# A change to a kernel

A Trainium2 kernel in raw Bass. Each change is traced through the code before it is run; then its result is given, and at the end why.

## The inputs

From the reference program:

~~~python
kernel_name = 'mk_seq_preln_d4_jaxref_r8_82fd76'
~~~

The reference program's inputs, by name, type and shape:

~~~text
L0_attn_x: float32 [2, 1024, 256]
L0_attn_Wq: float32 [256, 256]
L0_attn_bq: float32 [256]
L0_attn_Wk: float32 [256, 256]
L0_attn_bk: float32 [256]
L0_attn_Wv: float32 [256, 256]
L0_attn_bv: float32 [256]
L0_attn_Wo: float32 [256, 256]
L0_attn_bo: float32 [256]
L0_ffn_in_gamma: float32 [256]
L0_ffn_in_beta: float32 [256]
L0_ffn_agg_w: float32 [256, 256]
L0_ffn_agg_b: float32 [256]
L0_ffn_pn_gamma: float32 [256]
L0_ffn_pn_beta: float32 [256]
L0_ffn_d1_w: float32 [256, 1024]
L0_ffn_d1_b: float32 [1024]
L0_ffn_d2_w: float32 [1024, 256]
L0_ffn_d2_b: float32 [256]
L0_ffn_bc_w: float32 [256, 256]
L0_ffn_bc_b: float32 [256]
L0_ffn_gate_w: float32 [256, 256]
L0_ffn_gate_b: float32 [256]
L0_ffn_out_gamma: float32 [256]
L0_ffn_out_beta: float32 [256]
L1_attn_Wq: bfloat16 [4, 256, 256]
L1_attn_bq: bfloat16 [4, 256]
L1_attn_Wk: bfloat16 [4, 256, 256]
L1_attn_bk: bfloat16 [4, 256]
L1_attn_Wv: bfloat16 [4, 256, 256]
L1_attn_bv: bfloat16 [4, 256]
L1_attn_Wo: bfloat16 [4, 256, 256]
L1_attn_bo: bfloat16 [4, 256]
L1_ffn_w_norm: float32 [256]
L1_ffn_w_router: float32 [256, 32]
L1_ffn_w_gate: float32 [32, 256, 176]
L1_ffn_w_up: float32 [32, 256, 176]
L1_ffn_w_down: float32 [32, 176, 256]
L1_ffn_sw_gate: float32 [256, 704]
L1_ffn_sw_up: float32 [256, 704]
L1_ffn_sw_down: float32 [704, 256]
L1_ffn_w_shared_gate: float32 [256, 1]
L2_attn_ln_w: float32 [256]
L2_attn_ln_b: float32 [256]
L2_attn_in_proj_w: float32 [1288, 256]
L2_attn_dt_bias: float32 [8]
L2_attn_A_log: float32 [8]
L2_attn_Dp: float32 [8]
L2_attn_norm_w: float32 [512]
L2_attn_out_proj_w: float32 [256, 512]
L2_attn_fc1_w: float32 [1024, 256]
L2_attn_fc1_b: float32 [1024]
L2_attn_fc2_w: float32 [256, 1024]
L2_attn_fc2_b: float32 [256]
L2_ffn_gate_w: float32 [8, 256]
L2_ffn_expert_gate: float32 [8, 176, 256]
L2_ffn_expert_up: float32 [8, 176, 256]
L2_ffn_expert_down: float32 [8, 256, 176]
L2_ffn_shared_gate: float32 [352, 256]
L2_ffn_shared_up: float32 [352, 256]
L2_ffn_shared_down: float32 [256, 352]
L3_attn_w_qkvz: float32 [8192, 256]
L3_attn_w_ba: float32 [64, 256]
L3_attn_conv_w: float32 [6144, 1, 4]
L3_attn_A_log: float32 [32]
L3_attn_dt_bias: float32 [32]
L3_attn_norm_weight: float32 [64]
L3_attn_w_out: float32 [256, 2048]
L3_ffn_w_gate_up: float32 [2048, 256]
L3_ffn_w_proj: float32 [256, 1024]
~~~

## The kernel

This version passes the check below. Parts that the changes do not touch are left out, as marked.

~~~python
import numpy as np
from contextlib import ExitStack
import concourse.bass as bass
from concourse import mybir
FIRST_STAGE, LAST_STAGE = 0, 7
F32 = mybir.dt.float32
BF16 = mybir.dt.bfloat16
I32 = mybir.dt.int32
U32 = mybir.dt.uint32
ALU = mybir.AluOpType
ACT = mybir.ActivationFunctionType
AX = mybir.AxisListType
P = 128
B, S, H = 2, 1024, 256
# ... lines 15 to 17 left out
BANK = 512
# ... lines 19 to 21 left out
        sb = lambda name, shape, dt=F32: es.enter_context(nc.sbuf_tensor(name, shape, dt))
        self.x = sb("x_resid", [P, NT, H])
        self.h = sb("h_norm", [P, NT, H])
        self.hT = sb("h_normT", [P, KC, T])
# ... lines 26 to 28 left out
        self.ps = es.enter_context(nc.psum_tensor("ps", [P, 8, BANK], F32))
class Phase:
    def __init__(self, core, tag):
        self.core, self.nc, self.tag, self.es, self.sems = core, core.nc, tag, ExitStack(), []
# ... lines 33 to 41 left out
    def sb(self, name, shape, dt=F32):
        return self.es.enter_context(self.nc.sbuf_tensor(f"{self.tag}_{name}", shape, dt))
# ... lines 44 to 125 left out
    nc, ps, hT, dram = core.nc, core.ps, core.hT, core.dram
# ... lines 127 to 130 left out
        wo = ph.sb("wo", [P, HF0, PA0, H])
        cos, sin = ph.sb("cos", [P, S]), ph.sb("sin", [P, S])
        strip, pick = ph.sb("strip", [P, P]), ph.sb("pick", [P, HF0 * PA0, P])
        identb, pickb = ph.sb("identb", [P, P], BF16), ph.sb("pickb", [P, HF0 * PA0, P], BF16)
# ... lines 135 to 203 left out
            def project(n):
                f, i, c = pairs[n]
                bank = 2 * (n % 4) if f == 0 else 6
                if f == 0 and n >= 4:
                    pe.wait_ge(rotd, 2 * (n - 4) + 2)
                if f == 1:
                    pe.wait_ge(rotd, 2 * n)
                pe.wait_ge(wload1 if f else wload0, 16)
                for s in range(2):
                    for k in range(KC):
                        last = pe.matmul(ps[:, bank + s, :], wqk[:, f, k, 2 * c + s, :], hT[:, k, i * BANK:(i + 1) * BANK],
                                         start=(k == 0), stop=(k == KC - 1))
                last.then_inc(proj, 1)
# ... lines 217 to 285 left out
            def values(n):
                w, kt = rounds[n]
                f, b, qb, p = windows[w]
                c0 = first_col(w, kt)
                if kt == 0 and w >= 2:
                    pe.wait_ge(o_norm, w - 1)
                for s in range(4):
                    if s % 2 == 0:
                        pe.wait_ge(probs, 2 * n + s // 2 + 1)
                    head = 8 * f + 2 * s + p
                    last = pe.matmul(ps[strips(s), 6 + w % 2, c0:BANK], v[:, b * NQ + kt, head * VS:head * VS + VW],
                                     prob[:, (2 * n + s // 2) % 3, s % 2, c0:BANK], start=(kt == 0), stop=(kt == last_kt(w)),
                                     tile_position=(0, VW * s))
                    if s % 2:
                        last.then_inc(pv_done, 1)
# ... lines 301 to 370 left out
            def values(n):
                dve.wait_ge(vproj, n + 1)
                if n == 0:
                    dve.wait_ge(const2, 16 * 4)
                d = v[:, 2 * n:2 * n + 2, 0:NH0 * VS].rearrange("p t (h d) -> p t h d", d=VS)[:, :, :, 0:D0]
                for j in range(2):
                    last = dve.tensor_tensor(d[:, j], ps[:, 6 + n % 2, j * H:(j + 1) * H].rearrange("p (h d) -> p h d", d=D0),
                                             bv[:].rearrange("p (h d) -> p h d", d=D0), ALU.add)
                last.then_inc(v_done, 1)
# ... lines 380 to 411 left out
    wo = np.zeros((P, HF0, PA0, H), np.float32)
# ... lines 413 to 415 left out
        rows = slice(f * P, (f + 1) * P)
        for c, (w, bias) in enumerate((("Wq", "bq"), ("Wk", "bk"))):
# ... lines 418 to 447 left out
def thought0(core):
    nc, ps, hT, dram = core.nc, core.ps, core.hT, core.dram
    with Phase(core, "f0") as ph:
# ... lines 451 to 457 left out
        gate = ph.sb("gate", [P, NT, H])
        th, cen, sq, t = (ph.sb(n, [P, KC, B]) for n in ("th", "cen", "sq", "t"))
# ... lines 460 to 469 left out
        HALF = NT // B
        ON_POOL = 5
        chain = ps[:, 4, :]
        SUM, VAR, LIN = chain[:, 0:B], ps[:, 5, 0:B], ps[:, 6, 0:MC0 * B].rearrange("p (m b) -> p m b", b=B)
# ... lines 474 to 667 left out
    nc, ps, hT, dram = core.nc, core.ps, core.hT, core.dram
    with Phase(core, "a1") as ph:
        w16, b16 = ph.sb("w16", [P, LAYERS1 + 1, 4, KC, H], BF16), ph.sb("b16", [P, LAYERS1 + 1, 4, KC], BF16)
        w, bias = ph.sb("w", [P, 4, KC, H]), ph.sb("bias", [P, 4, KC])
# ... lines 672 to 676 left out
        nmax, nbias, rs, rinv = (ph.sb(n, [P, 2]) for n in ("nmax", "nbias", "rs", "rinv"))
# ... lines 678 to 854 left out
EG = 4
# ... lines 856 to 870 left out
    ps, hT = core.ps, core.hT
    for b, tb in enumerate(blocks):
# ... lines 873 to 897 left out
def route1(core, rows_in, wv, gidx, sgu, sd, sgate, wgu, wd):
    nc, ps, hT, dram, x1 = core.nc, core.ps, core.hT, core.dram, core.h
    with Phase(core, "r1") as ph:
        wn, wr = ph.sb("wn", [P, H]), ph.sb("wr", [P, KC, E1 + 1])
        before, base = ph.sb("before", [P, P]), ph.sb("base", [P, E1])
# ... lines 903 to 923 left out
        HALF = NT // 2
# ... lines 925 to 1080 left out
    nc, ps, dram = core.nc, core.ps, core.dram
# ... lines 1082 to 1167 left out
    nc, ps = core.nc, core.ps
# ... lines 1169 to 1221 left out
    gate, up = (g(n).reshape(E1 // EG, EG, KC, P, F1).transpose(0, 3, 1, 2, 4) for n in ("w_gate", "w_up"))
# ... lines 1223 to 1244 left out
    nc, ps, dram, h = core.nc, core.ps, core.dram, core.h
# ... lines 1246 to 1302 left out
    nc, ps, hT, dram = core.nc, core.ps, core.hT, core.dram
    with Phase(core, "c2") as ph:
        wtok, wz = ph.sb("wtok", [P, KC, TOKW2]), ph.sb("wz", [P, KC, DI2])
# ... lines 1306 to 1312 left out
        upto, after = ph.sb("upto", [P, P]), ph.sb("after", [P, P])
        identb, notyet = ph.sb("identb", [P, P], BF16), ph.sb("notyet", [P, 4, P], BF16)
# ... lines 1315 to 1317 left out
        gate = ph.sb("gate", [P, 2, DI2])
        dseg, dec = ph.sb("dseg", [P, 2, NH2, P]), ph.sb("dec", [P, 2, NH2, P])
# ... lines 1320 to 1322 left out
        sq = core.h[:, 0:2 * DI2 // H, :].rearrange("p (a t) n -> p a (t n)", a=2)
# ... lines 1324 to 1574 left out
    nc, ps, hT, dram = core.nc, core.ps, core.hT, core.dram
# ... lines 1576 to 1650 left out
    nc, ps, hT, dram = core.nc, core.ps, core.hT, core.dram
# ... lines 1652 to 1795 left out
    gate = np.concatenate([g("shared_gate"), g("expert_gate").reshape(-1, H)]).T
# ... lines 1797 to 1808 left out
NH3, DK3, CH3 = 32, 64, 64
PAIRS3 = NH3 // 2
TAPS3 = 4
NC3 = S // CH3
HALF = CH3
GC3 = NC3 // 2
UNITS3 = PAIRS3 * B
LV3 = 2
DB3 = CH3 >> LV3
DB2 = 2 * DB3
UPTO, AFTER, SUM, BLK = (slice(i * P, (i + 1) * P) for i in range(4))
LE, I64, NOTYET = (slice(4 * P + i * HALF, 4 * P + (i + 1) * HALF) for i in range(3))
MLO = slice(NOTYET.stop, NOTYET.stop + DB2)
EYE3 = slice(MLO.stop, MLO.stop + DB3 * DB3)
SIDE3 = slice(EYE3.stop, EYE3.stop + 2)
EPSO = slice(SIDE3.stop, SIDE3.stop + 1)
# ... lines 1825 to 1827 left out
        ct = outer.sb("const", [P, NCONST3])
# ... lines 1829 to 1833 left out
    nc, ps, hT, dram = core.nc, core.ps, core.hT, core.dram
# ... lines 1835 to 1839 left out
        flat = lambda v: v[:].rearrange("p b i c -> p (b i c)")
# ... lines 1841 to 1907 left out
def heads3(core, ct, beta, gl, eg, egr, gcs):
    nc, ps, hT, dram = core.nc, core.ps, core.hT, core.dram
    with Phase(core, "h3") as ph:
        w, wz, wo = ph.sb("w", [P, KC, 3, P]), ph.sb("wz", [P, KC, P]), ph.sb("wo", [P, H])
        cw, nw = ph.sb("cw", [P, PAIRS3, 3, TAPS3]), ph.sb("nw", [P, 1])
        identb, notyet = ph.sb("identb", [P, P], BF16), ph.sb("notyet", [P, GC3, HALF], BF16)
        compact = lambda name: ph.sb(name, [P, NC3, HALF])
        raw = ph.sb("raw", [P, 3, S])
        cv = ph.sb("cv", [P, 3, S])
        zs = ph.sb("zs", [P, 2, S])
        qsq = ph.sb("qsq", [P, 2, S])
        ka = [ph.sb(f"ka{n}", [P, NC3, 2, HALF]) for n in range(2)]
# ... lines 1920 to 1931 stand in the diff
        xm, xmT = wc_flat[:, 0:2 * DIAG], wc_flat[:, 2 * DIAG:4 * DIAG]
        tmp = ph.sb("tmp", [P, DIAG // 4])
        grid = lambda v: v.rearrange("p (i c) -> p i c", c=DB3)
        names = ("load", "wload", "wzload", "woload", "const", "proj", "ev", "pz", "zv", "cvd", "gmd", "trk", "trv", "ksqd", "own", "ssed",
                 "sqvr", "bepd", "kdd", "kev", "vev", "seg", "decd", "dbd", "egp", "egx", "qed", "qsqd", "kk", "ntd", "atd",
                 "ncd", "nqd", "ndd", "sub", "xdd", "nx", "yd", "y4d", "xy", "xd", "tt", "xtx", "uwp", "wd", "ud", "wk", "mtd", "ptd",
                 "sp", "sd", "loc", "op", "od", "sqod", "sqa", "msp", "lnd", "rsd", "rz", "ond", "yp", "xa")
        (load, wload, wzload, woload, const, proj, ev, pz, zv, cv_d, gm_d, trk, trv, ksq_d, own, sse_d,
         sqv_r, bep_d, kd_d, k_ev, v_ev, seg, dec_d, db_d, eg_p, egx, qe_d, qsq_d, kk, nt_d, at_d,
# ... lines 1941 to 1949 stand in the diff
        half = lambda g: slice(BANK * g, BANK * (g + 1))
        quarter = lambda r: slice(32 * r, 32 * r + 32)
        side = lambda r: slice(32 * (r % 2), 32 * (r % 2) + 32)
        cross = lambda h, c: (h + c) % 2
        mask = lambda m: ct[:, m].unsqueeze(1).broadcast_to([P, GC3, HALF])
        flat = lambda v: v.rearrange("p c n -> p (c n)")
        parted = lambda v: v.rearrange("p (j a) n -> p a j n", a=2)
# ... lines 1957 to 1963 stand in the diff
        by_parity = lambda v: each(v).unsqueeze(3).broadcast_to([P, 2, GC3, HALF])
        tap = lambda pr, kind, n: cw[:, at(pr), kind, n:n + 1].rearrange("p o n -> p (o n)")
        QSCALE = DK3 * 1e-3
# ... lines 1967 to 1980 left out
        def _(sp):
# ... lines 1982 to 1985 left out
            def load_wo(pr):
                sp.dma_start(wo[:], dram["d3_wo"][at(pr)].rearrange("o p n -> (o p) n")).then_inc(woload, 16)
# ... lines 1988 to 1992 left out
            def step(t, u, f, p):
                n, pr, b = u
                if b == 0 and p:
# ... lines 1996 to 2006 stand in the diff
            def gates(f):
                n, pr, b = f
                pool.wait_ge(sub, SUBS * n)
                for g in range(2):
                    pool.tensor_tensor(gm[:, grp(g), :], mask(LE), per_chunk(scal(gl, pr, b)[:, grp(g)]), ALU.mult).then_inc(gm_d, 1)
            def scaled(f):
                n, pr, b = f
                for g in range(2):
                    pool.wait_ge(bep_d, n + 1)
                    pool.wait_ge(dec_d, 2 * n + 2)
                    pool.tensor_tensor(dec[:, grp(g), :], dec[:, grp(g), :], per_chunk(bep[:, grp(g)]), ALU.mult).then_inc(db_d, 1)
# ... lines 2018 to 2024 stand in the diff
                n = f[0]
                c = Chain(pool, sub, SUBS * n)
                eye = ct[:, EYE3]
# ... lines 2028 to 2055 left out
            def start(f, p):
# ... lines 2057 to 2060 left out
                for g in range(2):
                    pool.tensor_tensor(gm[:, grp(g), :], mask(LE), per_chunk(scal(gl, f[1], f[2])[:, grp(g)]), ALU.mult).then_inc(gm_d, 1)
# ... lines 2063 to 2080 stand in the diff
            run(pool, start, step, end)
        @block.tensor
        def _(pe):
            pe.wait_ge(const, 3)
            def hold(sem, value):
                pe.wait_ge(sem, value)
                pe.nop(nofuse=True)
            def pair(out, lhsT, rhs, start=True, stop=True):
# ... lines 2089 to 2114 stand in the diff
                for c in range(NC3):
                    for h in range(2):
                        to = cross(h, c)
                        last = pe.matmul(ps[rows(to), B3 + c % 2, c // 2 * HALF:(c // 2 + 1) * HALF], cv[rows(h), kind, c * CH3:(c + 1) * CH3],
                                         ct[rows(h), I64], start=True, stop=True, tile_position=(64 * h, 64 * to))
                return last
            def turn_keys(f):
# ... lines 2122 to 2139 stand in the diff
                for g in range(2):
                    pe.matmul(ps[:, A3 + g, :], ct[:, SUM], flat(gm[:, grp(g), :]), start=True, stop=True).then_inc(eg_p, 1)
            def key_products(f, g):
                for c in range(GC3 * g, GC3 * (g + 1)):
                    for h in range(2):
                        to = cross(h, c)
                        last = pe.matmul(ps[rows(to), KK[g] + c % 2, c % GC3 // 2 * P:(c % GC3 // 2 + 1) * P], cv[rows(h), 0, c * CH3:(c + 1) * CH3],
                                         cv[rows(h), 0:2, c * CH3:(c + 1) * CH3], start=True, stop=True, tile_position=(64 * h, 64 * to))
                last.then_inc(kk, 1)
            def mean_square(t):
# ... lines 2150 to 2242 stand in the diff
                        for h in range(2):
                            to = cross(h, c)
# ... lines 2245 to 2273 stand in the diff
                    if c < NC3 - 1:
                        for h in range(2):
# ... lines 2276 to 2290 left out
                def across(c):
# ... lines 2292 to 2299 left out
                    for h in range(2):
                        last = pe.matmul(res(h, c), st[rows(h), c, :], pT[rows(h), c, :], start=False, stop=True,
                                         tile_position=(64 * h, 64 * (1 - h)))
# ... lines 2303 to 2305 left out
                for c in range(NC3):
                    if c >= 1:
# ... lines 2308 to 2321 stand in the diff
            act.wait_ge(load, 32)
            def projected(p, m):
# ... lines 2324 to 2338 stand in the diff
                act.activation(flat(ksq[:]), ps[:, B3:B3 + 2, :].rearrange("p a n -> p (a n)"), ACT.Square).then_inc(ksq_d, 1)
            def root_logs(f):
                act.wait_ge(sse_d, f[0] + 1)
                act.activation(sqv[:], sse[:], ACT.Ln).then_inc(sqv_r, 1)
            def roots(f):
                n = f[0]
                act.wait_ge(sqv_r, 2 * n + 1)
                act.activation(sqv[:], sqv[:], ACT.Exp, scale=0.5).then_inc(sqv_r, 1)
# ... lines 2347 to 2438 stand in the diff
                chunks = lambda v, a: v.rearrange("p (j a n) -> p a j n", a=2, n=CH3)[:, a]
                for a in range(2):
                    act.wait_ge(o_p, NC3 * n + NC3 - 1 + a)
# ... lines 2442 to 2451 left out
        def _(dve):
            LINKS = 3
            dve.wait_ge(load, 32)
            def convolve(p, e):
                n, pr, b = p
                kind, back = e // 3, e % 3 + 1
# ... lines 2458 to 2464 stand in the diff
                n, pr, b = f
# ... lines 2466 to 2476 left out
            def values(f):
                n, pr, b = f
                dve.wait_ge(trv, n + 1)
                dve.wait_ge(sqv_r, 2 * n + 2)
                dve.tensor_tensor(parted(vk[:, b, :, 0, :]), turned(B3), by_parity(sqv[:]), ALU.mult).then_inc(v_ev, 1)
            def decayed(f, g):
                n, pr, b = f
# ... lines 2484 to 2494 stand in the diff
                halves = nq.rearrange("p (i x c) -> p i x c", x=2, c=DB3)
# ... lines 2496 to 2498 left out
            def scatter(f, k):
                dve.wait_ge(sub, SUBS * (f[0] + 1))
                dve.transpose(blocks(xx[:, k]), (xm, xmT)[k]).then_inc(xd_d, 1)
            def gate(t):
                n = t[0]
                for g in range(2):
                    dve.wait_ge(rz, 2 * n + g + 1)
                    dve.wait_ge(sqo_d, 2 * n + 2)
                    dve.scalar_tensor_tensor(out=o[:, half(g)], in0=o[:, half(g)], scalar=nw[:, 0:1], in1=flat(rs[:, grp(g), :]),
                                             op0=ALU.mult, op1=ALU.mult).then_inc(on_d, 1)
            def add(t, k):
# ... lines 2510 to 2555 stand in the diff
                        last = dve.tensor_copy(st[:, 1, :], ps[:, D3, 0:HALF])
                    else:
# ... lines 2558 to 2572 stand in the diff
                    add(t, k)
# ... lines 2574 to 2583 stand in the diff
    c = np.zeros((P, NCONST3), np.float32)
# ... lines 2585 to 2612 left out
        self.core = core
# ... lines 2614 to 2616 left out
        self.scale = ph.sb("t3_scale", [P, WQ3 // GRP3], BF16)
        self.loaded, self.cast, self.own, self.ready = (ph.sem(f"t3_{n}") for n in ("loaded", "cast", "own", "ready"))
        self.kept = ph.sem("t3_kept")
        core.t3_q = core.nc.dram_tensor("t3_q", [P, W3], BF16).ap()
# ... lines 2621 to 2634 left out
        raw, w, hi, lo, mean, scale, thr = self.raw, self.w, self.hi, self.lo, self.mean, self.scale, self.thr
# ... lines 2636 to 2662 left out
    nc, ps = core.nc, core.ps
# ... lines 2664 to 2667 left out
        identb = ph.sb("identb", [P, P], BF16)
# ... lines 2669 to 2717 left out
    nc, ps = core.nc, core.ps
    NTB = T // BANK
    with Phase(core, "g3") as ph:
        silu, hid, sq = ph.sb("silu", [P, 3, BANK]), ph.sb("hid", [P, 2, MC3, BANK]), ph.sb("sq", [P, 2, MC3, BANK])
# ... lines 2722 to 2803 left out
    rows = lambda w: w.reshape(-1, P, w.shape[1]).transpose(1, 0, 2).reshape(P, -1)
# ... lines 2805 to 2810 left out
        core = Core(nc, es, dram)
# ... lines 2812 to 2818 left out
def kernel(**inputs):
# ... lines 2820 to 2829 left out
    for name, v in arrays.items():
        sent[f"in_{name}"] = np.ascontiguousarray(v)
        dram[name] = nc.dram_tensor(f"in_{name}", v.shape, _mybir.dt.from_np(v.dtype), kind="ExternalInput").ap()
    dram["out"] = nc.dram_tensor("out_x", (P, NT, H), _mybir.dt.float32, kind="ExternalOutput").ap()
# ... lines 2834 to 2836 left out
~~~

## The check

Each version is built for the chip and then run in the instruction-level simulator with its race detector on. The run must end, and the outputs must be finite and agree with the reference within bounds. A version can fail by a data race, a semaphore race, a deadlock, NaN or inf, wrong values, a read of memory that it has not written, or a refusal by the build. The simulator fills memory that was never written with NaN and refuses most reads of bytes that still belong to an earlier tile.

## Change 1, to the kernel above

~~~diff
--- before.py
+++ after.py
@@ -1920,12 +1920,13 @@
         vk = core.h[:].rearrange("p t n -> p (t n)").rearrange("p (b c a n) -> p b c a n", b=2, c=NC3, a=2)
         gm, dec, xT, mT, wc, u_, pT, st = (compact(n) for n in ("gm", "dec", "xT", "mT", "wc", "u", "pT", "st"))
         y, xx = ph.sb("y", [P, NC3, DB2]), ph.sb("xx", [P, 2, NC3, DB2])
-        qe, nT = ([ph.sb(f"{n}{b}", [P, NC3, HALF]) for b in range(2)] for n in ("qe", "nT"))
+        qe = [ph.sb(f"qe{b}", [P, NC3, HALF]) for b in range(2)]
+        nT, sq = compact("nT"), compact("sq")
         o = ph.sb("o", [P, S])
         ssr, sse, rec, bep, kds, sqv = (ph.sb(n, [P, NC3]) for n in ("ssr", "sse", "rec", "bep", "kds", "sqv"))
         ksq = dec
-        rs = u_
-        sqo = u_[:].rearrange("p c n -> p (c n)")
+        rs = sq
+        sqo = sq[:].rearrange("p c n -> p (c n)")
         DIAG = DB3 * DB3
         gm_flat, wc_flat = (v[:].rearrange("p c n -> p (c n)") for v in (gm, wc))
         nq, nd, xb = gm_flat[:, 0:2 * DIAG], gm_flat[:, 2 * DIAG:3 * DIAG], gm_flat[:, 3 * DIAG:4 * DIAG]
@@ -1941,9 +1942,12 @@
          nc_d, nq_d, nd_d, sub, xd_d, nx, y_d, y4_d, xy, x_d, tt, xtx, uw_p, w_d, u_d, wk, mt_d, pt_d,
          s_p, s_d, loc, o_p, o_d, sqo_d, sqa, ms_p, lnd, rs_d, rz, on_d, y_p, xa) = (ph.sem(n) for n in names)
         block = ph.block()
-        PLACE = (0, 2, 1)
         A3, B3, C3, D3 = 0, 2, 4, 6
-        UW = (C3, D3)
+        PROJ = (A3, A3 + 1, A3, A3 + 1, B3, B3 + 1)
+        GATE = (A3, B3)
+        YB, ZB, ZTB = A3 + 1, A3, B3 + 1
+        POUT = (B3, A3, B3 + 1, B3)
+        UW = (D3, C3)
         KK = (A3, B3)
         rows = lambda h: slice(64 * h, 64 * h + 64)
         grp = lambda g: slice(GC3 * g, GC3 * (g + 1))
@@ -1957,7 +1961,7 @@
         each = lambda v: v.rearrange("p (j a) -> p a j", a=2)
         turned = lambda n: ps[:, n:n + 2, :].rearrange("p a (j n) -> p a j n", n=HALF)
         wide = lambda n: ps[:, n:n + 2, :].rearrange("p a (j w n) -> p a j w n", w=2, n=HALF)
-        small = lambda n: ps[:, n, :].rearrange("p (x c n) -> p x c n", x=2, n=DB2)
+        small = lambda n: ps[:, n, :].rearrange("p (c n) -> p c n", n=DB2)
         at = lambda i: slice(i, i + 1) if isinstance(i, int) else bass.ds(i, 1)
         scal = lambda v, pr, b: v[:, b, at(pr), :].rearrange("p o c -> p (o c)")
         per_chunk = lambda v: v.unsqueeze(2).broadcast_to([P, v.shape[1], HALF])
@@ -1996,11 +2000,11 @@
                     sp.wait_ge(proj, 12 * (pr + 1))
                     load_w(pr + 1)
                 if b == 1:
+                    sp.wait_ge(y_p, 8 * pr) if not isinstance(pr, int) or pr > 0 else None
+                    load_wo(pr)
                     if f:
                         sp.wait_ge(pz, 4 * (pr + 1))
                         load_wz(pr + 1)
-                    sp.wait_ge(y_p, 8 * pr) if not isinstance(pr, int) or pr > 0 else None
-                    load_wo(pr)
             run(sp, start, step, lambda t: None)
         @block.gpsimd
         def _(pool):
@@ -2018,7 +2022,7 @@
             def decayed_queries(f):
                 n, pr, b = f
                 for g in range(2):
-                    pool.wait_ge(cv_d, 9 * n + 9)
+                    pool.wait_ge(cv_d, 9 * n + 6)
                     pool.wait_ge(egx, 2 * n + g + 1)
                     pool.tensor_tensor(flat(qe[b][:, grp(g), :]), flat(qe[b][:, grp(g), :]), cv[:, 1, half(g)], ALU.mult).then_inc(qe_d, 1)
             def solve(f):
@@ -2063,18 +2067,18 @@
                 scaled(f)
                 decayed_queries(f)
                 solve(f)
+                gates(p)
             def step(t, u, f, p):
-                if f:
-                    gates(f)
                 if t:
                     squares(t)
                 if f:
                     scaled(f)
+                    decayed_queries(f)
+                    solve(f)
                 if t:
                     gated(t)
-                if f:
-                    decayed_queries(f)
-                    solve(f)
+                if p:
+                    gates(p)
             def end(t):
                 squares(t)
                 gated(t)
@@ -2089,26 +2093,25 @@
                 for h in range(2):
                     last = pe.matmul(out(rows(h)), lhsT(rows(h)), rhs(rows(h)), start=start, stop=stop, tile_position=(64 * h, 64 * h))
                 return last
-            def little(n, x, g, lhsT, rhs, tiles):
-                for j in range(GC3):
-                    c = GC3 * g + j
+            def little(n, lhsT, rhs, tiles):
+                for c in range(NC3):
                     for r, to in tiles:
-                        last = pe.matmul(ps[quarter(to), n, x * BANK // 2 + j * DB2:x * BANK // 2 + (j + 1) * DB2], lhsT(r, c), rhs(r, c),
-                                         start=True, stop=True, tile_position=(32 * r, 32 * to))
+                        last = pe.matmul(ps[quarter(to), n, c * DB2:(c + 1) * DB2], lhsT(r, c), rhs(r, c), start=True, stop=True,
+                                         tile_position=(32 * r, 32 * to))
                 return last
             def project(p, m):
                 n, pr, b = p
                 kind, tb = m // 2, m % 2
                 pe.wait_ge(wload, 16 * pr + 16)
                 for k in range(KC):
-                    last = pe.matmul(ps[:, m % 4, :], w[:, k, kind, :], hT[:, k, b * S + tb * BANK:b * S + (tb + 1) * BANK],
+                    last = pe.matmul(ps[:, PROJ[m], :], w[:, k, kind, :], hT[:, k, b * S + tb * BANK:b * S + (tb + 1) * BANK],
                                      start=(k == 0), stop=(k == KC - 1))
                 last.then_inc(proj, 1)
-            def project_z(f, tb):
-                n, pr, b = f
+            def project_z(u, tb):
+                n, pr, b = u
                 pe.wait_ge(wzload, 16 * pr + 16)
                 for k in range(KC):
-                    last = pe.matmul(ps[:, B3 + tb, :], wz[:, k, :], hT[:, k, b * S + tb * BANK:b * S + (tb + 1) * BANK],
+                    last = pe.matmul(ps[:, GATE[tb], :], wz[:, k, :], hT[:, k, b * S + tb * BANK:b * S + (tb + 1) * BANK],
                                      start=(k == 0), stop=(k == KC - 1))
                 last.then_inc(pz, 1)
             def turn(kind):
@@ -2122,18 +2125,17 @@
                 hold(cv_d, 9 * f[0] + 3)
                 turn(0).then_inc(trk, 1)
             def turn_values(f):
-                hold(cv_d, 9 * f[0] + 6)
-                hold(k_ev, f[0] + 1)
+                hold(cv_d, 9 * f[0] + 9)
                 turn(2).then_inc(trv, 1)
             def decay(f):
                 n = f[0]
                 hold(gm_d, 2 * n + 2)
                 for a in range(2):
-                    pe.matmul(ps[:, D3 + a, :], identb[:], flat(notyet[:]), start=True, stop=False)
+                    pe.matmul(ps[:, A3 + a, :], identb[:], flat(notyet[:]), start=True, stop=False)
                 for a in range(2):
                     for h in range(2):
                         to = cross(h, a)
-                        last = pe.matmul(ps[rows(to), D3 + a, :], ct[rows(h), AFTER][:, rows(h)], parted(gm[rows(h)])[:, a], start=False,
+                        last = pe.matmul(ps[rows(to), A3 + a, :], ct[rows(h), AFTER][:, rows(h)], parted(gm[rows(h)])[:, a], start=False,
                                          stop=True, tile_position=(64 * h, 64 * to))
                 last.then_inc(seg, 1)
             def decay_upto(f):
@@ -2150,93 +2152,75 @@
                 n = t[0]
                 for g in range(2):
                     pe.wait_ge(sqa, 2 * n + g + 1)
-                    pe.matmul(ps[:, C3 + g, :], ct[:, BLK], sqo[:, half(g)], start=True, stop=True).then_inc(ms_p, 1)
+                    pe.matmul(ps[:, B3 + g, :], ct[:, BLK], sqo[:, half(g)], start=True, stop=True).then_inc(ms_p, 1)
             def project_out(t, k):
                 n, pr, b = t
                 pe.wait_ge(woload, 16 * pr + 16)
                 pe.wait_ge(on_d, 2 * n + k // 2 + 1)
                 for j in range(2):
                     tile = 2 * k + j
-                    last = pe.matmul(ps[:, k, j * H:(j + 1) * H], o[:, tile * P:(tile + 1) * P], wo[:], start=True, stop=True)
+                    last = pe.matmul(ps[:, POUT[k], j * H:(j + 1) * H], o[:, tile * P:(tile + 1) * P], wo[:], start=True, stop=True)
                 last.then_inc(y_p, 1)
+            DIAGONAL = [(r, r) for r in range(4)]
+            BELOW, ABOVE = [(0, 1), (2, 3)], [(1, 0), (3, 2)]
+            def inverse_y(f):
+                hold(xd_d, 2 * f[0] + 2)
+                little(YB, lambda r, c: nT[quarter(r), c, side(r)], lambda r, c: xx[quarter(r), 0, c, :], DIAGONAL).then_inc(nx, 1)
+            def inverse_z(f):
+                hold(y_d, f[0] + 1)
+                little(ZB, lambda r, c: xx[quarter(r), 1, c, :], lambda r, c: y[quarter(r), c, :], DIAGONAL).then_inc(xy, 1)
+            def inverse_zt(f):
+                little(ZTB, lambda r, c: y[quarter(r), c, :], lambda r, c: xx[quarter(r), 1, c, :], DIAGONAL).then_inc(xy, 1)
+            def inverse_below(f):
+                hold(x_d, 2 * f[0] + 1)
+                little(YB, lambda r, c: nT[quarter(r), c, side(r + 1)], lambda r, c: xx[quarter(r), 0, c, :], BELOW).then_inc(nx, 1)
+            def inverse_above(f):
+                hold(x_d, 2 * f[0] + 2)
+                hold(y4_d, 2 * f[0] + 2)
+                little(YB, lambda r, c: y[quarter(r), c, :], lambda r, c: xx[quarter(r), 1, c, :], ABOVE).then_inc(tt, 1)
             def start(f, p):
-                n = f[0]
                 for m in range(6):
-                    if m >= 4:
-                        pe.wait_ge(ev, m - 3)
+                    if m in (2, 3):
+                        pe.wait_ge(ev, m - 1)
                     project(f, m)
-                for tb in range(2):
-                    pe.wait_ge(ev, 3 + tb)
-                    project_z(f, tb)
                 hold(ev, 6)
-                hold(zv, 2)
                 turn_keys(f)
                 decay(f)
+                hold(cv_d, 6)
+                hold(dec_d, 2)
+                key_products(f, 0)
+                hold(k_ev, 1)
+                key_products(f, 1)
+                hold(at_d, 1)
+                decay_upto(f)
+                hold(at_d, 2)
                 turn_values(f)
-                decay_upto(f)
-                hold(cv_d, 9 * n + 9)
-                hold(egx, 2 * n + 2)
-                key_products(f, 0)
-                hold(v_ev, n + 1)
-                key_products(f, 1)
+                pe.wait_ge(egx, 2)
                 for m in range(6):
-                    if m < 4:
-                        pe.wait_ge(at_d, 2 * n + m // 2 + 1)
-                    else:
-                        pe.wait_ge(ev, 6 * p[0] + m - 3)
+                    if m in (2, 3):
+                        pe.wait_ge(ev, 6 + m - 1)
+                    if m == 4:
+                        pe.wait_ge(v_ev, 1)
                     project(p, m)
+                hold(ev, 10)
+                inverse_y(f)
+                inverse_z(f)
+                hold(ev, 12)
+                inverse_zt(f)
+                inverse_below(f)
+                inverse_above(f)
             def step(t, u, f, p):
                 n, pr, b = u
-                e = 4 * n
-                hold(xd_d, 2 * (n + 1))
+                if t:
+                    hold(xa, 4 * n)
                 if f:
-                    hold(ev, 6 * f[0] + 6)
-                elif t:
-                    hold(xa, 4 * t[0])
-                DIAGONAL = [(r, r) for r in range(4)]
-                BELOW, ABOVE = [(0, 1), (2, 3)], [(1, 0), (3, 2)]
-                for g in range(2):
-                    little(A3 + g, 0, g, lambda r, c: nT[b][quarter(r), c, side(r)], lambda r, c: xx[quarter(r), 0, c, :], DIAGONAL).then_inc(nx, 1)
-                if f:
-                    hold(zv, 2 * n + 2)
                     turn_keys(f)
-                if t:
-                    hold(sqo_d, 2 * n)
-                for g in range(2):
-                    hold(y_d, 2 * n + g + 1)
-                    little(C3 + g, 0, g, lambda r, c: xx[quarter(r), 1, c, :], lambda r, c: y[quarter(r), c, :], DIAGONAL)
-                    little(C3 + g, 1, g, lambda r, c: y[quarter(r), c, :], lambda r, c: xx[quarter(r), 1, c, :], DIAGONAL).then_inc(xy, 1)
-                if f:
-                    if t:
-                        hold(s_d, (NC3 - 1) * n)
-                    decay(f)
-                for g in range(2):
-                    hold(x_d, 2 * n + g + 1)
-                    little(A3 + g, 0, g, lambda r, c: nT[b][quarter(r), c, side(r + 1)], lambda r, c: xx[quarter(r), 0, c, :], BELOW).then_inc(nx, 1)
-                if t:
-                    mean_square(t)
-                for g in range(2):
-                    hold(y4_d, e + 2 * g + 2)
-                    little(A3 + g, 1, g, lambda r, c: y[quarter(r), c, :], lambda r, c: xx[quarter(r), 1, c, :], ABOVE).then_inc(tt, 1)
-                if f:
-                    turn_values(f)
-                    hold(xtx, 2 * e + 8)
-                    decay_upto(f)
-                    hold(dec_d, 2 * f[0] + 2)
-                if t:
-                    hold(lnd, 2 * n)
-                hold(v_ev, n + 1)
-                for g in range(2):
-                    hold(xtx, 2 * e + 6 + 2 * g)
+                def values_and_keys(g):
                     for c in range(GC3 * g, GC3 * (g + 1)):
                         last = pair(lambda r: ps[r, UW[g] + c % 2, c % GC3 // 2 * P:(c % GC3 // 2 + 1) * P],
                                     lambda r: xT[r, c, :], lambda r: vk[r, b, c, :, :])
                     last.then_inc(uw_p, 1)
-                if f:
-                    hold(cv_d, 9 * f[0] + 9)
-                    hold(egx, 2 * f[0] + 2)
-                    key_products(f, 0)
-                for g in range(2):
+                def key_sums(g):
                     hold(w_d, 2 * n + g + 1)
                     hold(u_d, 2 * n + g + 1)
                     for c in range(GC3 * g, GC3 * (g + 1)):
@@ -2245,29 +2229,91 @@
                             last = pe.matmul(ps[rows(to), UW[g] + c % 2, c % GC3 // 2 * P:(c % GC3 // 2 + 1) * P], wc[rows(h), c, :],
                                              ka[b][rows(h), c, :, :], start=True, stop=True, tile_position=(64 * h, 64 * to))
                     last.then_inc(wk, 1)
-                    if f and g == 0:
-                        hold(v_ev, f[0] + 1)
+                hold(xtx, 6 * n + 6)
+                hold(v_ev, n + 1)
+                if t:
+                    hold(s_d, (NC3 - 1) * n)
+                values_and_keys(0)
+                if f:
+                    decay(f)
+                if t:
+                    hold(sqo_d, 2 * n)
+                values_and_keys(1)
+                if f:
+                    hold(cv_d, 9 * f[0] + 6)
+                    hold(dec_d, 2 * f[0] + 2)
+                    key_products(f, 0)
+                for g in range(2):
+                    key_sums(g)
+                def single(c):
+                    if c == 0 and f:
+                        hold(k_ev, f[0] + 1)
                         key_products(f, 1)
-                def single(q):
-                    if t and q < 4:
-                        if f and q % 2 == 0:
-                            pe.wait_ge(at_d, 2 * f[0] + q // 2 + 1)
-                        project_out(t, q)
-                    m = q - 4
-                    if p and 0 <= m < 6:
-                        if m >= 4:
-                            pe.wait_ge(ev, 6 * p[0] + m - 3)
-                        elif t:
-                            pe.wait_ge(xa, 4 * t[0] + m + 1)
+                    if c == 1 and f:
+                        pe.wait_ge(at_d, 2 * f[0] + 1)
+                        decay_upto(f)
+                    if c == 2 and t:
+                        if f:
+                            pe.wait_ge(at_d, 2 * f[0] + 2)
+                        mean_square(t)
+                    if c == 5 and f:
+                        hold(at_d, 2 * f[0] + 2)
+                        if t:
+                            hold(lnd, 2 * n)
+                        turn_values(f)
+                    m = {3: 0, 4: 1, 6: 2, 7: 3, 8: 4, 9: 5}.get(c)
+                    if p and m is not None:
+                        if m == 0:
+                            pe.wait_ge(egx, 2 * f[0] + 2)
+                        if m in (2, 3):
+                            pe.wait_ge(ev, 6 * p[0] + m - 1)
+                        if m == 4:
+                            pe.wait_ge(v_ev, f[0] + 1)
+                        project(p, m)
+                    if c == 10:
+                        if p:
+                            pe.wait_ge(ev, 6 * p[0] + 3)
+                        elif f:
+                            pe.wait_ge(egx, 2 * f[0] + 2)
+                        project_z(u, 0)
+                        if f:
+                            if p:
+                                hold(ev, 6 * p[0] + 4)
+                            inverse_y(f)
+                    if c == 11:
+                        if p:
+                            pe.wait_ge(ev, 6 * p[0] + 5)
+                        elif f:
+                            pe.wait_ge(v_ev, f[0] + 1)
                         else:
-                            pe.wait_ge(at_d, 2 * f[0] + m // 2 + 1)
-                        project(p, m)
-                    if f and m in (6, 7):
-                        if p:
-                            pe.wait_ge(ev, 6 * p[0] + m - 3)
-                        else:
-                            pe.wait_ge(xa, 4 * t[0] + m - 3)
-                        project_z(f, m - 6)
+                            pe.wait_ge(lnd, 2 * n)
+                        project_z(u, 1)
+                        if f:
+                            hold(zv, 2 * n + 1)
+                            inverse_z(f)
+                    if c == 12:
+                        if f:
+                            if p:
+                                hold(ev, 6 * p[0] + 6)
+                            inverse_zt(f)
+                        if t:
+                            pe.wait_ge(zv, 2 * n + 2)
+                            project_out(t, 0)
+                    if c == 13:
+                        if f:
+                            inverse_below(f)
+                        if t:
+                            project_out(t, 1)
+                    if c == 14:
+                        if t:
+                            if f:
+                                pe.wait_ge(x_d, 2 * f[0] + 2)
+                            project_out(t, 2)
+                        if f:
+                            inverse_above(f)
+                    if c == 15 and t:
+                        pe.wait_ge(xa, 4 * n + 1)
+                        project_out(t, 3)
                 hold(mt_d, 2 * n + 2)
                 hold(pt_d, 2 * n + 2)
                 def within(c):
@@ -2308,14 +2354,17 @@
                         across(c)
                     if c < NC3 - 1:
                         within(c + 1)
-                        single(c)
+                    single(c)
             def end(t):
                 n = t[0]
-                pe.wait_ge(sqo_d, 2 * n + 2)
+                pe.wait_ge(xa, 4 * n + 4)
                 mean_square(t)
+                pe.wait_ge(lnd, 2 * n + 2)
                 for k in range(4):
+                    if k == 3:
+                        pe.wait_ge(xa, 4 * n + 5)
                     project_out(t, k)
-                pe.wait_ge(xa, 4 * UNITS3)
+                pe.wait_ge(xa, 4 * UNITS3 + 4)
             run(pe, start, step, end)
         @block.scalar
         def _(act):
@@ -2324,15 +2373,15 @@
                 n, pr, b = p
                 kind, tb = m // 2, m % 2
                 act.wait_ge(proj, 6 * n + m + 1)
-                src = ps[:, m % 4, :]
-                if m == 4 and not (isinstance(n, int) and n == 0):
+                src = ps[:, PROJ[m], :]
+                if m == 2 and not (isinstance(n, int) and n == 0):
                     act.wait_ge(qe_d, 2 * n)
                 act.activation(raw[:, kind, half(tb)], src, ACT.Copy)
-                act.activation(cv[:, PLACE[kind], half(tb)], src, ACT.Copy, scale=tap(pr, kind, TAPS3 - 1)).then_inc(ev, 1)
-            def gate_logits(f, tb):
-                n, pr, b = f
+                act.activation(cv[:, kind, half(tb)], src, ACT.Copy, scale=tap(pr, kind, TAPS3 - 1)).then_inc(ev, 1)
+            def gate_logits(u, tb):
+                n, pr, b = u
                 act.wait_ge(pz, 2 * n + tb + 1)
-                act.activation(zs[:, b, half(tb)], ps[:, B3 + tb, :], ACT.Sigmoid).then_inc(zv, 1)
+                act.activation(zs[:, b, half(tb)], ps[:, GATE[tb], :], ACT.Sigmoid).then_inc(zv, 1)
             def key_squares(f):
                 n = f[0]
                 act.wait_ge(trk, n + 1)
@@ -2347,92 +2396,98 @@
             def decays(f):
                 n = f[0]
                 act.wait_ge(seg, n + 1)
+                act.wait_ge(sse_d, n + 1)
                 for a in range(2):
-                    act.activation(parted(dec)[:, a], ps[:, D3 + a, :].rearrange("p (j n) -> p j n", n=HALF), ACT.Exp).then_inc(dec_d, 1)
+                    act.activation(parted(dec)[:, a], ps[:, A3 + a, :].rearrange("p (j n) -> p j n", n=HALF), ACT.Exp).then_inc(dec_d, 1)
             def decays_upto(f):
                 n, pr, b = f
                 for g in range(2):
                     act.wait_ge(eg_p, 2 * n + g + 1)
                     act.activation(flat(qe[b][:, grp(g), :]), ps[:, A3 + g, :], ACT.Exp).then_inc(egx, 1)
-            def query_squares(f):
+            def query_squares(f, t=None):
                 n, pr, b = f
-                act.wait_ge(cv_d, 9 * n + 9)
+                if t:
+                    act.wait_ge(sqa, 2 * t[0] + 2)
+                act.wait_ge(cv_d, 9 * n + 6)
                 for h in range(2):
                     act.activation(qsq[rows(1 - h), b, :], cv[rows(h), 1, :], ACT.Square, scale=QSCALE).then_inc(qsq_d, 1)
             def compacted(f):
                 n, pr, b = f
                 act.wait_ge(nt_d, 2 * n + 2)
                 for r in range(4):
-                    act.activation(y[quarter(r), :, :], nT[b][quarter(r), :, side(r)], ACT.Copy).then_inc(nc_d, 1)
+                    act.activation(y[quarter(r), :, :], nT[quarter(r), :, side(r)], ACT.Copy).then_inc(nc_d, 1)
             def logs(t):
                 n = t[0]
                 for g in range(2):
                     act.wait_ge(ms_p, 2 * n + g + 1)
-                    act.activation(flat(rs[:, grp(g), :]), ps[:, C3 + g, :], ACT.Ln, bias=ct[:, EPSO]).then_inc(lnd, 1)
+                    act.activation(flat(rs[:, grp(g), :]), ps[:, B3 + g, :], ACT.Ln, bias=ct[:, EPSO]).then_inc(lnd, 1)
             def norms(t):
                 n = t[0]
                 for g in range(2):
                     act.wait_ge(lnd, 2 * n + g + 1)
                     act.activation(flat(rs[:, grp(g), :]), flat(rs[:, grp(g), :]), ACT.Exp, scale=-0.5).then_inc(rs_d, 1)
+            def inverse_pieces(f):
+                n = f[0]
+                act.wait_ge(x_d, 2 * n + 2)
+                for r in range(4):
+                    act.activation(xT[quarter(r), :, side(r)], xx[quarter(r), 1, :, :], ACT.Copy).then_inc(xtx, 1)
+                act.wait_ge(nx, 2 * n + 2)
+                for r in (1, 3):
+                    act.activation(y[quarter(r), :, :], small(YB)[quarter(r)], ACT.Copy).then_inc(y4_d, 1)
+                act.wait_ge(tt, n + 1)
+                for r in (0, 2):
+                    act.activation(xT[quarter(r), :, DB2:HALF], small(YB)[quarter(r)], ACT.Copy, scale=-1.0).then_inc(xtx, 1)
             def start(f, p):
                 for m in range(6):
                     projected(f, m)
-                for tb in range(2):
-                    gate_logits(f, tb)
                 key_squares(f)
                 root_logs(f)
                 roots(f)
                 decays(f)
+                compacted(f)
                 decays_upto(f)
                 query_squares(f)
-                compacted(f)
                 for m in range(6):
                     projected(p, m)
+                inverse_pieces(f)
             def step(t, u, f, p):
                 n, pr, b = u
-                e = 4 * n
-                if f:
-                    key_squares(f)
-                act.wait_ge(x_d, 2 * n + 2)
-                for r in range(4):
-                    act.activation(xT[quarter(r), :, side(r)], xx[quarter(r), 1, :, :], ACT.Copy).then_inc(xtx, 1)
-                for g in range(2):
-                    act.wait_ge(nx, e + 3 + g)
-                    for r in (1, 3):
-                        act.activation(y[quarter(r), grp(g), :], small(A3 + g)[quarter(r), 0], ACT.Copy).then_inc(y4_d, 1)
-                for g in range(2):
-                    act.wait_ge(tt, 2 * n + g + 1)
-                    for r in (0, 2):
-                        act.activation(xT[quarter(r), grp(g), DB2:HALF], small(A3 + g)[quarter(r), 1], ACT.Copy, scale=-1.0).then_inc(xtx, 1)
-                if f:
-                    root_logs(f)
-                if t:
-                    logs(t)
-                if f:
-                    roots(f)
-                    decays(f)
-                if t:
-                    norms(t)
-                if f:
-                    decays_upto(f)
-                if t:
-                    act.wait_ge(on_d, 2 * n)
-                for g in range(2):
+                def parts(g):
                     act.wait_ge(uw_p, 2 * n + g + 1)
                     act.activation(parted(wc[:, grp(g), :]), wide(UW[g])[:, :, :, 1, :], ACT.Copy).then_inc(w_d, 1)
                     act.activation(parted(u_[:, grp(g), :]), wide(UW[g])[:, :, :, 0, :], ACT.Copy).then_inc(u_d, 1)
+                if f:
+                    key_squares(f)
+                parts(0)
+                if f:
+                    decays(f)
+                parts(1)
                 for g in range(2):
                     act.wait_ge(wk, 2 * n + g + 1)
                     act.activation(parted(mT[:, grp(g), :]), wide(UW[g])[:, :, :, 0, :], ACT.Copy).then_inc(mt_d, 1)
                 if f:
-                    query_squares(f)
                     compacted(f)
+                    decays_upto(f)
+                    root_logs(f)
+                if t:
+                    logs(t)
                 if p:
-                    for m in range(6):
+                    projected(p, 0)
+                if f:
+                    roots(f)
+                if t:
+                    norms(t)
+                if p:
+                    projected(p, 1)
+                if f:
+                    query_squares(f, t)
+                if p:
+                    for m in range(2, 6):
                         projected(p, m)
+                for tb in range(2):
+                    gate_logits(u, tb)
                 if f:
-                    for tb in range(2):
-                        gate_logits(f, tb)
+                    inverse_pieces(f)
                 outputs(t, u)
             def outputs(t, u):
                 n = u[0]
@@ -2458,7 +2513,7 @@
                 dve.wait_ge(ev, 6 * n + 2 * kind + 2)
                 if back >= 2:
                     dve.wait_ge(cv_d, 9 * n + e)
-                d = cv[:, PLACE[kind], back:S]
+                d = cv[:, kind, back:S]
                 dve.scalar_tensor_tensor(out=d, in0=raw[:, kind, 0:S - back], scalar=tap(pr, kind, TAPS3 - 1 - back), in1=d,
                                          op0=ALU.mult, op1=ALU.add).then_inc(cv_d, 1)
             def keys(f):
@@ -2484,11 +2539,12 @@
                 src = wide(KK[g])
                 dve.wait_ge(kk, 2 * n + g + 1)
                 dve.wait_ge(db_d, 2 * n + g + 1)
-                dve.tensor_tensor(parted(nT[b][:, grp(g), :]), src[:, :, :, 0, :], parted(dec[:, grp(g), :]), ALU.mult).then_inc(nt_d, 1)
+                dve.tensor_tensor(parted(nT[:, grp(g), :]), src[:, :, :, 0, :], parted(dec[:, grp(g), :]), ALU.mult).then_inc(nt_d, 1)
                 dve.tensor_tensor(parted(ka[b][:, grp(g), 1, :]), src[:, :, :, 1, :], parted(dec[:, grp(g), :]), ALU.mult).then_inc(at_d, 1)
             def diagonals(f):
                 n = f[0]
                 dve.wait_ge(nc_d, 4 * (n + 1))
+                dve.wait_ge(eg_p, 2 * (n + 1))
                 dve.transpose(nq, blocks(y[:])).then_inc(nq_d, 1)
             def gather(f):
                 n = f[0]
@@ -2510,46 +2566,39 @@
                 n, pr, b = t
                 dve.wait_ge(y_p, 4 * n + k + 1)
                 xs = core.x[:, NQ * b + 2 * k:NQ * b + 2 * k + 2, :]
-                dve.tensor_tensor(xs, ps[:, k, :].rearrange("p (t n) -> p t n", t=2), xs, ALU.add).then_inc(xa, 1)
+                dve.tensor_tensor(xs, ps[:, POUT[k], :].rearrange("p (t n) -> p t n", t=2), xs, ALU.add).then_inc(xa, 1)
+            def masked(f):
+                dve.wait_ge(nx, 2 * f[0] + 1)
+                dve.tensor_tensor(y[:], small(YB), ct[:, MLO].unsqueeze(1).broadcast_to([P, NC3, DB2]), ALU.mult).then_inc(y_d, 1)
+            def refined(f, k):
+                dve.wait_ge(xy, 2 * f[0] + k + 1)
+                dve.tensor_tensor(xx[:, k], xx[:, k], small((ZB, ZTB)[k]), ALU.subtract).then_inc(x_d, 1)
             def start(f, p):
+                dve.sem_inc(xa, 4)
                 for e in range(9):
                     convolve(f, e)
                 keys(f)
-                values(f)
                 for g in range(2):
                     decayed(f, g)
+                values(f)
                 diagonals(f)
                 gather(f)
                 for e in range(6):
                     convolve(p, e)
                 for k in range(2):
                     scatter(f, k)
+                masked(f)
+                for k in range(2):
+                    refined(f, k)
             def step(t, u, f, p):
                 n, pr, b = u
-                e = 4 * n
-                for g in range(2):
-                    dve.wait_ge(nx, e + g + 1)
-                    dve.tensor_tensor(y[:, grp(g), :], small(A3 + g)[:, 0], ct[:, MLO].unsqueeze(1).broadcast_to([P, GC3, DB2]),
-                                      ALU.mult).then_inc(y_d, 1)
-                for g in range(2):
-                    dve.wait_ge(xy, 2 * n + g + 1)
-                    dve.tensor_tensor(xx[:, :, grp(g), :], xx[:, :, grp(g), :], small(C3 + g), ALU.subtract).then_inc(x_d, 1)
                 if f:
                     keys(f)
-                    convolve(f, 6)
-                    values(f)
-                    convolve(f, 7)
-                    convolve(f, 8)
-                if t:
-                    gate(t)
-                if f:
                     decayed(f, 0)
                 for g in range(2):
                     dve.wait_ge(mt_d, 2 * n + g + 1)
                     dve.wait_ge(qe_d, 2 * n + g + 1)
                     dve.tensor_tensor(parted(pT[:, grp(g), :]), wide(UW[g])[:, :, :, 1, :], parted(qe[b][:, grp(g), :]), ALU.add).then_inc(pt_d, 1)
-                    if f and g == 0:
-                        decayed(f, 1)
                 for q in range(NC3 - 1):
                     dve.wait_ge(s_p, (NC3 - 1) * n + q + 1)
                     if q == 0:
@@ -2558,15 +2607,35 @@
                         last = dve.scalar_tensor_tensor(out=st[:, q + 1, :], in0=st[:, q, :], scalar=scal(gcs, pr, b)[:, q:q + 1],
                                                         in1=ps[:, D3 + q % 2, 0:HALF], op0=ALU.mult, op1=ALU.add)
                     last.then_inc(s_d, 1)
-                    if t and 1 <= q <= 4:
-                        add(t, q - 1)
+                    if f and q == 0:
+                        decayed(f, 1)
+                    if f and q in (1, 3, 4):
+                        convolve(f, {1: 6, 3: 7, 4: 8}[q])
                     if f and q == 2:
                         diagonals(f)
                         gather(f)
-                    if p and 6 <= q <= 11:
+                    if f and q == 5:
+                        values(f)
+                    if p and 6 <= q <= 9:
                         convolve(p, q - 6)
-                    if f and q >= 13:
-                        scatter(f, q - 13)
+                    if f and q == 10:
+                        for k in range(2):
+                            scatter(f, k)
+                        masked(f)
+                    if t and q == 11:
+                        gate(t)
+                    if p and q == 11:
+                        convolve(p, 4)
+                    if f and q == 12:
+                        for k in range(2):
+                            refined(f, k)
+                    if t and q >= 13:
+                        add(t, q - 13)
+                    if p and q == 13:
+                        convolve(p, 5)
+                if t:
+                    for k in (2, 3):
+                        add(t, k)
             def end(t):
                 gate(t)
                 for k in range(4):
@@ -2574,10 +2643,10 @@
             run(dve, start, step, end)
 def layout_attention3(a):
     g = lambda n: a["L3_attn_" + n]
-    w = g("w_qkvz").reshape(PAIRS3, 2, 4, DK3, H)[:, :, [1, 2, 0, 3]]
+    w = g("w_qkvz").reshape(PAIRS3, 2, 4, DK3, H)[:, :, [1, 0, 2, 3]]
     w = w.transpose(0, 4, 2, 1, 3)
     w = np.concatenate([w[:, :, :3], w[:, :, 3:, ::-1]], 2).reshape(PAIRS3, KC, P, 4, P).transpose(0, 2, 1, 3, 4)
-    cw = g("conv_w").reshape(3, PAIRS3, P, TAPS3)[[1, 2, 0]].transpose(2, 1, 0, 3)
+    cw = g("conv_w").reshape(3, PAIRS3, P, TAPS3)[[1, 0, 2]].transpose(2, 1, 0, 3)
     wba = g("w_ba").reshape(PAIRS3, 2, 2, H).transpose(3, 1, 2, 0).reshape(KC, P, 2, 2 * PAIRS3).transpose(1, 0, 2, 3)
     dtb = np.zeros((1, 2, 2 * PAIRS3), np.float32)
     dtb[0, :, PAIRS3:] = g("dt_bias").reshape(PAIRS3, 2).T
~~~

### Trace

1. Hunks in order.
- Buffers: `nT` goes from two copies to one. `sq` is added, and `rs`/`sqo` move from `u_` to `sq`.
- Banks: `PROJ`, `GATE`, `YB`, `ZB`, `ZTB` and `POUT` are new, `UW=(D3,C3)`, and `small` covers a full bank.
- SP: `load_wo` now precedes the `pz` wait.
- Pool: `cv_d` target 9n+6, solve before gated, gates for `p` last.
- PE: the inverse of `f` moves into step `u` and is split over `single(c)`. Z projection is for `u`. Output projection moves to c=12..15.
- ACT: `PLACE` removed, `on_d` wait removed, `sse_d` and `sqa` waits added, `inverse_pieces` added.
- DVE: `sem_inc(xa, 4)`, an `eg_p` wait, a new interleave over q.
- Layout: weight and conv order become k, q, v.

2. Space and layout. Two `nT` copies become `nT` plus `sq`, each [P,16,64], so there is no growth. `cv[:, kind]` now holds k, q, v at 0, 1, 2. `key_products` uses `cv[.., 0:2, ..]`, `decayed_queries` uses index 1, and values use 2. The permutations `[1, 0, 2, 3]` and `[1, 0, 2]` agree with that. `small` needs 16*32 = 512 columns, exactly one bank.

3. Semaphore counts per unit.
- `nx`: 2 (y, below); masked waits 2f+1, ACT waits 2n+2.
- `xy`: 2; refined waits 2f+k+1.
- `x_d`: 2; `y_d`: 1; `y4_d`: 2 (r=1,3); `tt`: 1.
- `xtx`: 4+2 = 6, matching `hold(xtx, 6 * n + 6)`.
- `xa`: after the preload of 4, step n begins with adds through unit n-2, which is 4(n-1)+4 = 4n, as held. Then 4n+1 means `add(t,0)`. In `end`, n=31: 4n+4 = 128 covers units 0..30, and the final wait 132 is all adds plus 4. All agree.

4. PSUM banks 0 and 1 through a middle step.
- `decay(f)` follows `hold(xtx, 6n+6)` (YB reads done) and `hold(xa, 4n)` (`POUT[1]` read).
- `key_products(f,0)` holds `dec_d` 2f+2. `decay_upto` waits `at_d` 2f+1. `project(p,0)` waits `egx` 2f+2. m=2,3 wait `ev` for m-2.
- `project_z(u,0)` waits `ev` 6p+3. `inverse_y` holds 6p+4 for bank 1, and `inverse_z` holds `zv` 2n+1 for bank 0.
- `project_out(t,1)` into bank 0 follows `inverse_below`, which held `x_d` 2f+1. Closed.

5. Banks 2 and 3.
- `turn_keys` follows `xa` 4n. `key_products(f,1)` holds `k_ev`, and the earlier `dec_d` hold puts the ACT squares behind it.
- `mean_square` waits `at_d` 2f+2. `turn_values` holds `lnd` 2n. m=4 waits `v_ev` f+1.
- `project_z(u,1)` waits `ev` 6p+5 and `inverse_zt` holds 6p+6.
- `project_out(t,0)` waits `zv` 2n+2, k=2 waits `x_d` 2f+2, and k=3 waits `xa` 4n+1, the read of the same bank `POUT[0]`. Closed.

6. Banks 4 to 7. `values_and_keys(0)` fills D3 after `s_d` 15n, and `values_and_keys(1)` fills C3 after `sqo_d` 2n. `key_sums` waits both `w_d` and `u_d`. The recurrence begins after `mt_d` and `pt_d`. DVE's `pT` waits `mt_d`, so ACT and DVE do not read one bank together.

7. Can the inverse in one bank collide? `inverse_above` writes quadrants 0 and 2 of YB while ACT reads 1 and 3. It holds `y4_d` first anyway. ACT's final read is of 0 and 2 after `tt`. DVE's masked read precedes `x_d`, which `inverse_below` holds. No collision.

8. Is there a deadlock through DVE?
- At q=10 `scatter` and `masked` wait `sub` and `nx`. PE's `single(10)` needs `across(10)`, hence `s_d` from q=9. `inverse_z` at c=11 needs `y_d` from q=10.
- At q=12 `refined` needs `xy` from c=11 and the front of c=12, both issued before `project_out(t,0)` waits `on_d`; gate ran at q=11.
- `add(t,0)` at q=13 needs c=12.
- Pool runs scaled, queries, solve, gated: `egx` comes from c=1, `gather` from q=2, and `rs_d` from ACT after c=2. `gated` is before q=11 needs it.
- ACT's `query_squares(f, t)` waits `sqa`, which pool issues first in its step. No cycle appears.

9. Edges. n=0: t branches are skipped and `start` has done y, z, zt, below, above. With f but no p, c=10 waits `egx`, c=11 `v_ev`. With neither, `project_z(u,1)` waits `lnd` 2n. `end` holds `xa` 4n+4 before mean_square into 2 and 3, and B3's gate read was covered by `zv`. In `start`, `project(p,0)` follows `egx` 2, m=4 follows `v_ev` 1, and `inverse_zt` follows `ev` 12.

10. Aliases.
- `dec` holds the squares: `decays` now waits `sse_d` before overwriting.
- `gm` holds `nq`: `diagonals` waits `eg_p` 2(n+1). `gates(p)` is after pool's own solve.
- `wc` holds `xm`: the next `parts` follows `xtx`, later than scatter.
- Single `nT`: the last read, `inverse_below(u)`, precedes the PE's next `kk`, which `decayed` waits.
- `qsq[b]`: f shares b with t, and the `sqa` wait covers squares(t).
- `cv[:, 1]`: m=2 waits `qe_d` 2n, and ACT's own squares precede it.

11. SP. `load_wz(pr+1)` waits `pz` 4(pr+1), reached in step 2pr+1 itself. Had `load_wo(pr)` stayed behind it, `woload`, needed at c=12, would still come, since `pz` completes at c=11. With the new order `load_wo` waits only `y_p` 8pr, finished in step 2pr. Closed.

12. Does `outputs(t, u)` overwrite `o` while `project_out(t, 2)` and `(t, 3)` still read it? ACT waits `o_p` at NC3*n+15+a, and those projections now stand at c=14 and c=15, behind `across(c)`. The printed `o_p` wait alone would not order them, and the `on_d` wait was removed. Yet the function takes `t`, which no printed line of it uses, and the lines after its `o_p` wait are left out. A wait there on `y_p` for `t` would order both `o` and, through `on_d`, the `sq` reads by gate. No cycle would follow, since c=15 waits DVE's `add(t,0)` but nothing from this call of `outputs`. The printed lines do not decide this.

13. Weighing. Counts, banks, aliases and edges close on printed waits. The riskiest access is ACT's write of `o` beside `project_out(t, 3)`. If the unseen part has no `t` wait, the failure would be a data race. The unused `t` argument speaks for a wait there. The forecast is a pass, with that race as the main alternative.

Verdict before the run: it passes the check (chance of passing: 66 in 100).

### Result

The version failed with a data race.

~~~text
RaceCondition: Single-core race (core 0)
WRITE(h3_cv) without proper synchronization with prior op READ(h3_cv) which is Activation instruction #911, but this WRITE is only synchronized with Activation instructions through #907.
Prior Instruction I-18969 : ACT Activation wait:S[h3_cvd]>=15 out=[dt.float32@h3_qsq_set+132096:[[2048, 64], [1, 1024]]] in=[dt.float32@h3_cv_set+1024:[[3072, 64], [1, 1024]], 0, 0.064, 0] func=ActivationFunctionType.Square  update:S[h3_qsqd]++1
Current Instruction I-18974 : ACT Activation out=[dt.float32@h3_cv_set+1024:[[3072, 128], [1, 512]]] in=[dt.float32@ps_set:[[4096, 128], [1, 512]], 0, dt.float32@h3_cw_set+19:[[192, 128], [1, 1]], 0] func=ActivationFunctionType.Copy  update:S[h3_ev]++1
~~~

## Trying a fix

`I-18969` is `query_squares` for unit 1 (`cv_d` 9*1+6 = 15), reading `cv[:, 1]`; `I-18974` is the copy in `projected(p, 2)` writing it. Step 10 trusted program order, which is no completion. Pool's `qe_d` says nothing of ACT's squares, and PE's m=2 waits only `ev` of m=0. The change put `projected(p, 0)` and `projected(p, 1)` before `query_squares(f, t)`, so that chain stops short at #907, before #911. The write needs both squares complete: `qsq_d` at 2*n, n being p's index, beside the `qe_d` wait; this also fits `start`. Moving the projections back would undo the new order. The printed lines likewise leave `outputs` overwriting `o` beside `project_out(t, 2)` and `(t, 3)`; `y_p` at 4*n orders that, even if a left-out line likely does.

~~~diff
--- before.py
+++ after.py
@@ -2377,4 +2377,5 @@
                 if m == 2 and not (isinstance(n, int) and n == 0):
                     act.wait_ge(qe_d, 2 * n)
+                    act.wait_ge(qsq_d, 2 * n)
                 act.activation(raw[:, kind, half(tb)], src, ACT.Copy)
                 act.activation(cv[:, kind, half(tb)], src, ACT.Copy, scale=tap(pr, kind, TAPS3 - 1)).then_inc(ev, 1)
@@ -2492,4 +2493,6 @@
             def outputs(t, u):
                 n = u[0]
+                if t:
+                    act.wait_ge(y_p, 4 * n)
                 chunks = lambda v, a: v.rearrange("p (j a n) -> p a j n", a=2, n=CH3)[:, a]
                 for a in range(2):
~~~

Units 0 to n-1 give exactly 2*n increments of `qsq_d`, all issued before m=2, so the wait ends and covers both reads. `y_p` reaches 4*n after `project_out(t, 3)`, which needs `add(t, 0)` but nothing from `outputs`, so no cycle forms. No buffer grows. The remaining risk is a later race through left-out pool or output lines, hidden until now; a pass is more likely than not. Chance of passing: 77 in 100.

The patched version passed the check.

The pass confirms that the `qsq_d` wait cures the reported fault; the patched version was not run on a chip. The `y_p` wait in `outputs` rests on a guess at left-out lines, and no run tested it alone, so it is not proven needed: a left-out line may already give that order.

## Why change 1 failed

The deciding rule comes from the message: the checker wants a semaphore path even between these two Activation instructions of one engine. The added wait is a true ordering.

Before the change all squares preceded `projected(p, 0)`, so `ev` through PE to `proj` carried the order.

On a chip harm is unlikely (not run): the Trainium skill gives ScalarE a strict FIFO with about 93 ns overlap between neighbours, and the second square and the `raw` copy stand between.

The trace in hindsight. Step 10 went wrong: "m=2 waits `qe_d` 2n, and ACT's own squares precede it." Its `qe_d` clause is true, but that wait covers Pool's read of `cv[:, 1]`, not ACT's squares. Following `proj` back through `pe.wait_ge(ev, 6 * p[0] + m - 1)` would have shown the gap in `step`. In `start` the squares still precede `projected(p, 0)`, so the same wait covers them there; the trace did not compare the two orders.

Step 13 therefore wrongly counted the aliases as closed. The race feared in step 12, `outputs` against `project_out` on `o`, was not the reported failure. The runs do not settle it: the failing run reported a pair of the first step, where `t` is absent, and the patched version has a wait there. The counts recomputed from step 3 hold.

To carry over. When a reader is moved past an instruction whose completion used to order a later overwrite on the same engine, follow the waits before that overwrite back, through other engines where needed, to the instructions that increment them, and check that at least one path starts at the read or at a later compute instruction of its engine, or that an explicit drain of that engine stands between; issue order alone did not satisfy this checker here.
